# A change to a kernel

A Trainium2 kernel in raw Bass. Each change is traced through the code before it is run; then its result is given, and at the end why.

## The inputs

The reference program's inputs, by name, type and shape:

~~~text
x: float32 [8, 1024, 128]
adj: float32 [8, 1024, 1024]
L0_gnn_W_t: float32 [128, 128]
L0_gnn_b_t: float32 [128]
L0_gnn_W_h: float32 [128, 128]
L0_gnn_theta: float32 [128, 128]
L0_ffn_Wr: float32 [128, 8]
L0_ffn_W1s: float32 [128, 512]
L0_ffn_b1s: float32 [512]
L0_ffn_W2s: float32 [512, 128]
L0_ffn_b2s: float32 [128]
L0_ffn_W1p: float32 [8, 128, 512]
L0_ffn_b1p: float32 [8, 512]
L0_ffn_W2p: float32 [8, 512, 128]
L0_ffn_b2p: float32 [8, 128]
L1_gnn_W_lin: float32 [128, 128]
L1_gnn_b_lin: float32 [128]
L1_gnn_W_q: float32 [128, 128]
L1_gnn_W_k: float32 [128, 128]
L1_gnn_ln_g: float32 [128]
L1_gnn_ln_b: float32 [128]
L1_ffn_W_fx: float32 [512, 128]
L1_ffn_b_fx: float32 [512]
L1_ffn_W_x: float32 [512, 128]
L1_ffn_b_x: float32 [512]
L1_ffn_W_slice: float32 [64, 64]
L1_ffn_b_slice: float32 [64]
L1_ffn_temperature: float32 [1, 8, 1, 1]
L1_ffn_hy_in_w: float32 [1168, 512]
L1_ffn_hy_conv_w: float32 [640, 3]
L1_ffn_hy_conv_b: float32 [640]
L1_ffn_hy_dt_bias: float32 [8]
L1_ffn_hy_A_log: float32 [8]
L1_ffn_hy_D: float32 [8]
L1_ffn_hy_fcD_w: float32 [8, 512]
L1_ffn_hy_norm_w: float32 [512]
L1_ffn_hy_out_w: float32 [512, 512]
L1_ffn_out_w: float32 [128, 512]
L1_ffn_out_b: float32 [128]
~~~

## The kernel

This version passes the check below. Parts that the changes do not touch are left out, as marked.

~~~python
import concourse.bass as bass
from concourse import mybir
from contextlib import ExitStack
fp32 = mybir.dt.float32
fp32r = mybir.dt.float32r
ALU = mybir.AluOpType
ACT = mybir.ActivationFunctionType
AX = mybir.AxisListType
P = 128
B, N, D = 8, 1024, 128
T = N // P
HALF = 512
# ... lines 13 to 16 left out
G = 512
RT = G // P
TOK = B * N
TILES = TOK // P
SHARED = TOK // G
ROUTED = 2 * TOK // G + E_N - 1
# ... lines 23 to 25 left out
CAP = TOK + G
K_MAX = TOK // G
ROWS = E_N * CAP + E_N * G
NW, NR = 4, 6
i32, u32 = mybir.dt.int32, mybir.dt.uint32
class Chain:
    def __init__(self, eng, sem):
        self.eng, self.sem, self.base, self.n = eng, sem, 0, 0
# ... lines 34 to 38 left out
    def wait(self):
        self.eng.wait_ge(self.sem, self.base + self.n)
    def link(self, ins):
        self.step(ins)
        self.wait()
# ... lines 44 to 53 left out
def wait(eng, sem, value):
    if not isinstance(value, int) or value > 0:
        eng.wait_ge(sem, value)
def tiled(x):
    return x.rearrange("(t p) d -> p t d", p=P)
def transposes(pe, out, src, ident):
    last = []
    for t in range(T):
        mm = pe.transpose(out[:, t, :], src[:, t, :], ident[:, :])
# ... lines 63 to 65 left out
class LayerNorm:
# ... lines 67 to 75 left out
    def stats(self, dve, x, i, u):
        chain = Chain(dve, self.step)
        chain.at(3 * i)
        st, sums = self.st, self.sums
        for t in range(T):
            ins = dve.bn_stats(st[:, t, :], x[:, t, :])
        chain.link(ins)
        dve.tensor_tensor(sums[:, :, :], st[:, :, 1:3], st[:, :, 4:6], ALU.add)
        chain.link(dve.tensor_tensor(self.dm[:, :], st[:, :, 1], st[:, :, 4], ALU.subtract))
        dve.tensor_scalar(self.mean[u][:, :], sums[:, :, 0], 0.5, None, ALU.mult)
        dve.scalar_tensor_tensor(out=self.dm2[:, :], in0=self.dm[:, :], scalar=0.25, in1=self.dm[:, :],
                                 op0=ALU.mult, op1=ALU.mult)
        chain.link(dve.tensor_scalar(self.var[:, :], sums[:, :, 1], 1.0 / D, LN_EPS, ALU.mult, ALU.add))
        dve.tensor_tensor(self.ve[u][:, :], self.var[:, :], self.dm2[:, :], ALU.add).then_inc(self.var_ready, 1)
# ... lines 90 to 92 left out
    def apply(self, dve, x, xn, i, u):
        dve.wait_ge(self.rstd_ready, i + 1)
        for t in range(T):
            ins = dve.tensor_scalar(xn[:, t, :], x[:, t, :], self.mean[u][:, t:t + 1], self.rstd[u][:, t:t + 1],
                                    ALU.subtract, ALU.mult)
        return ins
def setup_stage(nc, ident, done_sems):
    with ExitStack() as ctx:
# ... lines 101 to 104 left out
        def _(pool):
            pool.memset(ident[:, :], 0.0).then_inc(zeroed, 1)
            pool.wait_ge(zeroed, 1)
            pool.affine_select(out=ident[:, :], in_=ident[:, :], compare_op=ALU.not_equal, fill=1.0,
                               base=0, pattern=[[-1, P]], channel_multiplier=1).then_inc(zeroed, 1)
            pool.wait_ge(zeroed, 2)
def front_stage(nc, x_in, x_mid, xT_all, sums, rows, ys, adjT, W_t, b_t, W_h, theta, Wr, blobs, b2_rows, ident, results, done_sems):
    with ExitStack() as ctx:
        sb = lambda name, shape, dt=fp32: ctx.enter_context(nc.sbuf_tensor("a_" + name, shape, dt))
        ps = lambda name, shape: ctx.enter_context(nc.psum_tensor("a_" + name, shape, fp32))
        def sem(name):
            done_sems.append(ctx.enter_context(nc.semaphore("a_" + name)))
            return done_sems[-1]
# ... lines 118 to 128 left out
        X = [sb(f"X{u}", [P, T, D]) for u in range(2)]
        R = [sb(f"R{u}", [P, T, D]) for u in range(2)]
# ... lines 131 to 166 left out
        hT = [carve(2, BLOB + u * FT * G, [FT, G]) for u in range(2)]
        b2s = carve(2, BLOB + 2 * FT * G, [D])
        xT = [carve(0, u * G, [G]) for u in range(3)]
        Y = [carve(0, (3 + u) * G, [RT, D]) for u in range(3)]
        Rr = [carve(0, (6 + u) * G, [RT, D]) for u in range(3)]
# ... lines 172 to 181 left out
        UP = [DG[:, f * G:(f + 1) * G] for f in range(2)]
        TX = AG[:, 0:G].rearrange("p (t n) -> p t n", t=RT)
        YB = [AG[:, G:2 * G].rearrange("p (t n) -> p t n", t=RT), TP[:, RT:2 * RT, :]]
        w_loaded, consts = sem("w_loaded"), sem("consts")
        x_loaded = [sem(f"x_loaded{u}") for u in range(2)]
        r_loaded = [sem(f"r_loaded{u}") for u in range(2)]
# ... lines 188 to 191 left out
        xn_ready, xnT_psum, xnT_ready = sem("xn_ready"), sem("xnT_psum"), sem("xnT_ready")
# ... lines 193 to 229 left out
        half = lambda h: slice(h * HALF, (h + 1) * HALF)
        mid_rows = x_mid.rearrange("b n d -> (b n) d")
        @block.sync
        def _(sp):
            sp.dma_start(X[0][:, :, :], tiled(x_in[0])).then_inc(x_loaded[0], 16)
            def load_x(i):
                wait(sp, xn_ready, i - 1)
                sp.dma_start(X[i % 2][:, :, :], tiled(x_in[i])).then_inc(x_loaded[i % 2], 16)
# ... lines 238 to 243 left out
            def store_mid(i):
                sp.wait_ge(out_ready, i + 1)
                sp.dma_start(tiled(x_mid[i]), R[i % 2][:, :, :]).then_inc(mid_stored, 16)
            def load_r(i):
# ... lines 248 to 250 left out
                sp.dma_start(R[i % 2][:, :, :], tiled(x_in[i])).then_inc(r_loaded[i % 2], 16)
# ... lines 252 to 259 left out
            load_x(1)
            load_adj(1)
            sp.wait_ge(consts, 10)
            for e in range(E_N):
                sp.dma_start(tiled(rows[E_N * CAP + e * G:E_N * CAP + (e + 1) * G, :]), zero[:, :, :]).then_inc(filled, 16)
            for i in range(B):
                if i + 2 < B:
                    load_adj(i + 2)
                    load_x(i + 2)
# ... lines 269 to 273 left out
            def load_shared(g):
# ... lines 275 to 281 left out
                sp.dma_start(Rr[g % 3], tiled(mid_rows[bass.ts(g, G), :])).then_inc(mid_loaded[g % 3], 16)
            def row_at(g):
                return sp.value_load(row_of[0:1, g - SHARED:g - SHARED + 1], min_val=0, max_val=ROWS - G)
            def load_rows(g):
                if g >= SHARED + NR:
                    sp.wait_ge(y_ready, g - NR + 1)
                sp.dma_start(rows_of(g), tiled(rows[bass.ds(row_at(g), G), :])).then_inc(rows_loaded[(g - SHARED) % NR], 16)
# ... lines 289 to 296 left out
            def store_y(g):
                sp.wait_ge(y_ready, g + 1)
                to = sums[bass.ts(g, G), :] if g < SHARED else ys[bass.ts(g - SHARED, G), :]
                sp.dma_start(tiled(to), Y[g % 3]).then_inc(y_stored[g % 3], 16)
# ... lines 301 to 316 left out
            for e in range(E_N):
                end = sp.value_load(end_of[0:1, e:e + 1], min_val=0, max_val=E_N * CAP)
                sp.dma_start(tiled(rows[bass.ds(end, G), :]), zero[:, :, :]).then_inc(filled, 16)
# ... lines 320 to 339 left out
        def _(pool):
            limit = pool.to_reg(ROWS - 1)
# ... lines 342 to 347 left out
            pool.iota(steps_i[:, :, :], pattern=[[0, E_N], [G, K_MAX]], base=0, channel_multiplier=0).then_inc(consts, 1)
# ... lines 349 to 359 left out
            def scatter(i, part):
# ... lines 361 to 363 left out
                for n in part:
                    k, t = divmod(n, T)
                    pool.indirect_dma_start(
                        rows, bass.IndirectOffsetOnAxis(ap=slots[:, k, T * i + t:T * i + t + 1], axis=0),
                        S[i % 3][k][:, t, :], None, bounds_check=limit).then_inc(sent[i % 3], 16)
# ... lines 369 to 386 left out
        def _(pe):
            def x_transposes(i):
                pe.wait_ge(xn_ready, i + 1)
                pe.wait_ge(deg_ready, i + 1)
                for mm in transposes(pe, TP, xn, ident):
                    mm.then_inc(xnT_psum, 1)
            def x2_transposes(r):
                pe.wait_ge(s_ready, 2 * r + 1)
                pe.wait_ge(H_ready, T * min(r + 2, B))
                wait(pe, rank_read, r)
                for t in range(T):
                    mm = pe.transpose(FG[:, t // 4, t % 4 * P:(t % 4 + 1) * P], S[r % 3][0][:, t, 0:D], ident[:, :])
                    if t % 4 == 3:
                        mm.then_inc(x2T_psum, 1)
            def out_transposes(i):
                pe.wait_ge(agg_ready, NH * i + NH)
                pe.wait_ge(xnT_ready, NH * min(i + 2, B))
                wait(pe, dif_ready, i)
                transposes(pe, TP, aggT[:, :].rearrange("p (t n) -> p t n", t=T), ident)[-1].then_inc(out_psum, 1)
# ... lines 406 to 436 left out
            def degree_transposes(i):
# ... lines 438 to 442 left out
                transposes(pe, TP, dpart[:, :].rearrange("p (t n) -> p t n", t=T), ident)[-1].then_inc(degT_psum, 1)
# ... lines 444 to 450 left out
            def row_transposes(g):
# ... lines 452 to 456 left out
                for t in range(RT):
                    mm = pe.transpose(TX[:, t, :], rows_of(g)[:, t, 0:D], ident[:, :])
# ... lines 459 to 530 left out
        def _(act):
# ... lines 532 to 551 left out
            def normalise_in(i):
                act.wait_ge(shift1, i + 1)
                wait(act, xnT_psum, NH * i)
                for t in range(T):
                    ins = act.activation(xn[:, t, :], X[i % 2][:, t, :], ACT.Identity, bias=shift[0][:, t:t + 1],
                                         scale=n1.rstd[i % 2][:, t:t + 1])
                ins.then_inc(xn_ready, 1)
            def normalise_mid(i):
# ... lines 560 to 562 left out
                for k in range(2):
                    for t in range(T):
                        ins = act.activation(S[i % 3][k][:, t, 0:D], R[i % 2][:, t, :], ACT.Identity,
# ... lines 566 to 619 left out
        def _(dve):
# ... lines 621 to 625 left out
            def stats_in(i):
                dve.wait_ge(x_loaded[i % 2], 16 * (i // 2 + 1))
                n1.stats(dve, X[i % 2], i, i % 2)
            def make_shift(n, k, i, done):
                dve.wait_ge(n.rstd_ready, i + 1)
                if i > 0:
                    if k == 0:
                        dve.wait_ge(xn_ready, i)
# ... lines 634 to 637 left out
            def read_degrees(i):
                dve.wait_ge(degT_psum, i + 1)
                link(dve.tensor_reduce(dsum[:, :], TP[:, :, :].rearrange("p t (g c) -> p t c g", c=32)[:, :, 0, :], AX.X, ALU.add))
                wait(dve, norm_ready, i)
                dve.tensor_scalar(deg[:, :], dsum[:, :], 1e-6, None, ALU.add).then_inc(deg_ready, 1)
            def read_transform(i):
                dve.wait_ge(norm_ready, i + 1)
                wait(dve, agg_psum, NH * i)
# ... lines 646 to 649 left out
            def finish(i):
# ... lines 651 to 659 left out
                dve.wait_ge(r_loaded[u], 16 * (i // 2 + 1))
# ... lines 661 to 665 left out
                link(dve.scalar_tensor_tensor(out=R[u][:, :, :], in0=O[:, :, :], scalar=0.0, in1=R[u][:, :, :],
                                              op0=ALU.max, op1=ALU.add))
                dve.wait_ge(E_ready, i + 1)
                dve.scalar_tensor_tensor(out=R[u][:, :, :], in0=E[:, :, :], scalar=-1.0, in1=R[u][:, :, :],
                                         op0=ALU.add, op1=ALU.add).then_inc(out_ready, 1)
                dve.wait_ge(out_ready, i + 1)
                n2.stats(dve, R[u], i, u)
            def choose(r):
                dve.wait_ge(logits_psum, r + 1)
                wait(dve, rank_psum, r)
                link(dve.tensor_copy(Lg[:, :, :], LG))
                for k in range(2):
                    if k == 0:
                        wait(dve, share_ready, r)
                    link(dve.tensor_reduce(top[k][:, :], Lg[:, :, :], AX.X, ALU.max))
                    link(dve.tensor_tensor(eq[:, :, :], Lg[:, :, :], wide(top[k][:, :]), ALU.is_equal))
                    link(dve.tensor_tensor(sc[:, :, :], eq[:, :, :], order[:, :, :], ALU.mult))
                    link(dve.tensor_reduce(best[:, :], sc[:, :, :], AX.X, ALU.max))
# ... lines 684 to 690 left out
            def place(r):
# ... lines 692 to 698 left out
                for k in range(2):
                    link(dve.tensor_tensor(chosen[:, :, :], by_tile(hot[k][:, :, :]), pos[:, :, :], ALU.mult))
                    link(dve.tensor_reduce(slot_f[:, k, T * r:T * r + T], chosen[:, :, :].rearrange("p e t -> p t e"), AX.X, ALU.add))
# ... lines 702 to 707 left out
            def make_table():
# ... lines 709 to 711 left out
                link(dve.tensor_reduce(n_groups[:, :], hit[:, :, :], AX.X, ALU.add))
# ... lines 713 to 715 left out
                dve.tensor_reduce(expert_f[:, :], past[:, :, :], AX.X, ALU.add)
                link(dve.tensor_tensor(passed[:, :, :], past[:, :, :], n_groups[:, :].unsqueeze(1).to_broadcast(
                    [P, ROUTED, E_N]), ALU.mult))
                link(dve.tensor_reduce(done_f[:, :], passed[:, :, :], AX.X, ALU.add))
# ... lines 720 to 722 left out
                dve.tensor_scalar(row_f[:, :], done_f[:, :], float(G), None, ALU.mult)
                link(dve.tensor_scalar(expert_f[:, :], expert_f[:, :], float(CAP), None, ALU.mult))
                dve.tensor_tensor(row_of[:, :], row_f[:, :], expert_f[:, :], ALU.add).then_inc(table_ready, 1)
            def make_results():
                dve.wait_ge(table_ready, 1)
                link(dve.tensor_copy(place_f[:, :, :], slot_f[:, :, :]))
                link(dve.tensor_scalar(step_up[:, 1:E_N], n_groups[:, 0:E_N - 1], float(G), float(-CAP), ALU.mult, ALU.add))
# ... lines 730 to 737 left out
            def read_y(g):
# ... lines 739 to 742 left out
                if g < SHARED:
                    dve.wait_ge(mid_loaded[u], ring_count(g))
                    dve.tensor_tensor(Y[u], YB[g % 2], Rr[u], ALU.add).then_inc(y_read, 1)
                    dve.wait_ge(y_read, g + 1)
                    dve.tensor_tensor(Y[u], Y[u], b2s.unsqueeze(1).to_broadcast([P, RT, D]), ALU.add).then_inc(y_ready, 1)
                else:
                    dve.tensor_tensor(Y[u], YB[g % 2], b2r[(g - SHARED) % NW].unsqueeze(1).to_broadcast([P, RT, D]), ALU.add).then_inc(y_read, 1)
                    dve.wait_ge(y_read, g + 1)
                    for t in range(RT):
                        ins = dve.tensor_scalar(Y[u][:, t, :], Y[u][:, t, :], rows_of(g)[:, t, D:D + 1], None, ALU.mult)
                    ins.then_inc(y_ready, 1)
            stats_in(0)
            make_shift(n1, 0, 0, shift1)
            read_degrees(0)
            stats_in(1)
            dve.wait_ge(w_loaded, 80)
            dve.wait_ge(consts, 10)
            dve.tensor_copy(order[:, :, :], order_i[:, :, :])
            dve.tensor_copy(steps[:, :, :], steps_i[:, :, :])
            dve.tensor_copy(group[:, :], group_i[:, :])
            dve.tensor_copy(first[:, :], first_i[:, :])
            link(dve.tensor_copy(base[:, :], first_i[:, :]))
            for i in range(B):
                if i + 1 < B:
                    make_shift(n1, 0, i + 1, shift1)
                read_transform(i)
                if i >= 1:
                    finish(i - 1)
                if i >= 2:
                    choose(i - 2)
                if i >= 1:
                    make_shift(n2, 1, i - 1, shift2)
                if i + 2 < B:
                    stats_in(i + 2)
                if i + 1 < B:
                    read_degrees(i + 1)
                if i >= 2:
                    place(i - 2)
            finish(B - 1)
            choose(B - 2)
            make_shift(n2, 1, B - 1, shift2)
            read_y(0)
            place(B - 2)
            read_y(1)
            read_y(2)
            choose(B - 1)
            read_y(3)
            place(B - 1)
            make_table()
            make_results()
            for g in range(4, GROUPS):
                if SHARED <= g + 2 < GROUPS:
                    copy_x(g + 2)
                read_y(g)
HEADS, HD = 4, D // 4
STEPS = NH * T
LEAD = 2
UNITS = STEPS + LEAD
ADJ_BUFS = 4
SIDE = {0: ("k1", 0), 1: ("q1", 0), 2: ("deg1", -1), 3: ("y0", -2), 5: ("y1", -2), 6: ("x0", 0), 7: ("x1", 0),
        8: ("xn0", 1), 9: ("xn1", 1), 10: ("deg0", 0), 11: ("q0", 1), 13: ("k0", 1)}
def is_graph(i):
    return 0 <= i < B
def side_counts():
    order = [(what, 0) for what in ("xn0", "xn1", "q0", "k0")]
    for i in range(B + 2):
        for n in range(STEPS):
            what, shift = SIDE.get(n, (None, 0))
            if what and is_graph(i + shift):
                order.append((what, i + shift))
    return {key: k + 1 for k, key in enumerate(order)}
def attention_gnn_stage(nc, x_in, ys, slots, kept, x_out, adjT, W_lin, b_lin, W_q, W_k, ln_g, ln_b, ident, done_sems):
    with ExitStack() as ctx:
        sb = lambda name, shape, dt=fp32: ctx.enter_context(nc.sbuf_tensor("c_" + name, shape, dt))
        ps = lambda name, shape: ctx.enter_context(nc.psum_tensor("c_" + name, shape, fp32))
        sem = lambda name: ctx.enter_context(nc.semaphore("c_" + name))
        W = sb("W", [P, 3, D])
        bias, gain, shift = sb("bias", [P, D]), sb("gain", [P, D]), sb("shift", [P, D])
        ones = sb("ones", [P, HD])
        power = sb("power", [P, T * HEADS])
# ... lines 823 to 830 stand in the diff
        deg, mask, raw = sb("deg", [P, T, HEADS]), sb("mask", [P, T, HEADS]), sb("raw", [P, T, HEADS])
        dis = [sb(f"dis{u}", [P, T, HEADS]) for u in range(2)]
        S = ps("S", [P, HEADS, HALF])
        YA = ps("YA", [P, NH, HALF])
# ... lines 835 to 845 stand in the diff
        ah_dve = sem("ah_dve")
        dg_psum, ds_ready, deg_ready, raw_ready = sem("dg_psum"), sem("ds_ready"), sem("deg_ready"), sem("raw_ready")
        qk_ready, xs_ready = sem("qk_ready"), sem("xs_ready")
        y_psum, yT_ready, yg_ready = sem("y_psum"), sem("yT_ready"), sem("yg_ready")
        shifted, out_ready = sem("shifted"), sem("out_ready")
        dve_step = sem("dve_step")
        block = ctx.enter_context(nc.Block())
        full = side_counts()
        by_head = lambda a: a.rearrange("p t (h c) -> p t h c", h=HEADS)
        quarter = lambda a: a.rearrange("p (t n) -> p t n", n=P)
        flat = lambda a: a.rearrange("p t d -> p (t d)")
        row = lambda b: b.rearrange("(a n) -> a n", a=1).to_broadcast([P, D])
        cols = lambda half: slice(half * HALF, (half + 1) * HALF)
        tiles = lambda half: slice(half * 4, half * 4 + 4)
        def wait_multiplied(eng, g):
            eng.wait_ge(ah_dve, g + 1)
        @block.sync
        def _(sp):
            for k, w in enumerate((W_q, W_k, W_lin)):
                sp.dma_start(W[:, k, :], w).then_inc(w_loaded, 16)
            for dst, src in ((bias, b_lin), (gain, ln_g), (shift, ln_b)):
                sp.dma_start(dst[:, :], row(src)).then_inc(w_loaded, 16)
            def load_adj(g):
                if g >= B * STEPS:
                    return
                i, n = divmod(g, STEPS)
                half, t = divmod(n, T)
                if g >= ADJ_BUFS:
# ... lines 874 to 890 stand in the diff
                    if n == 0 and is_graph(i + 1):
                        keep_x(i + 1)
# ... lines 893 to 899 stand in the diff
                        sp.dma_start(tiled(x_out[i - 2]), Y[:, :, :]).then_inc(stored, 16)
            sp.wait_ge(stored, 16 * B)
        @block.gpsimd
        def _(pool):
            for done in done_sems:
                pool.sem_clear(done)
            limit = pool.to_reg(ROUTED * G - 1)
            pool.memset(power[:, :], -0.5).then_inc(consts, 1)
            pool.memset(ones[:, :], 1.0).then_inc(consts, 1)
            pool.wait_ge(w_loaded, 96)
            pool.wait_ge(consts, 1)
            wide = lambda a: a[:, :].unsqueeze(1).to_broadcast([P, T, D])
            def root(i, half):
# ... lines 913 to 954 stand in the diff
            pe.wait_ge(consts, 2)
            def scores(i, n):
                g = STEPS * i + n
                half, t = divmod(n, T)
                if n == 0:
                    pe.wait_ge(qk_ready, 4 * i + 2)
                if n == T // 2:
                    pe.wait_ge(qk_ready, 4 * i + 3)
                if n == T:
                    pe.wait_ge(qk_ready, 4 * i + 4)
                wait(pe, att_ready, g)
                for h in range(HEADS):
                    rows = slice(h * HD, (h + 1) * HD)
                    mm = pe.matmul(S[:, h, :], K[rows, t * P:(t + 1) * P], Q[rows, cols(half)], start=True, stop=True)
                mm.then_inc(s_psum, 1)
            def products(i, n):
                half, t = divmod(n, T)
                if n == 0:
                    pe.wait_ge(xs_ready, 2 * i + 1)
                if n == T // 2:
                    pe.wait_ge(xs_ready, 2 * i + 2)
                if t == 0 and i > 0:
                    pe.wait_ge(yT_ready, NH * (i - 1) + half + 1)
                ah = AH[(STEPS * i + n) % UNITS]
                for h in range(HEADS):
                    mm = pe.matmul(YA[h * HD:(h + 1) * HD, half, :], XT[:, t, h * HD:(h + 1) * HD], ah[:, h, :],
                                   start=(t == 0), stop=(t == T - 1))
                mm.then_inc(y_psum, 1)
            def degrees(i, n):
                g = STEPS * i + n
                half, t = divmod(n, T)
                if t == 0:
                    wait(pe, ds_ready, NH * i + half)
                wait_multiplied(pe, g)
                ah = AH[g % UNITS]
                for h in range(HEADS):
                    mm = pe.matmul(DG[h * HD:(h + 1) * HD, :], ones[:, :], ah[:, h, :], start=(t == 0), stop=(t == T - 1))
                if t == T - 1:
                    mm.then_inc(dg_psum, 1)
            def side(what, i):
                count = full[what, i]
                wait(pe, side_free, count - 1)
                half = int(what[-1])
                if what[:-1] == "deg":
                    pe.wait_ge(ds_ready, NH * i + half + 1)
                    for c in range(4):
                        mm = pe.transpose(M[:, c * P:(c + 1) * P], DS[:, c * P:(c + 1) * P], ident[:, :])
                elif what[:-1] == "y":
                    pe.wait_ge(yT_ready, NH * i + half + 1)
                    for c in range(4):
                        mm = pe.transpose(M[:, c * P:(c + 1) * P], YT[:, (4 * half + c) * P:(4 * half + c + 1) * P], ident[:, :])
# ... lines 1006 to 1012 stand in the diff
                                       start=True, stop=True)
                else:
                    mm = pe.matmul(M[:, :], W[:, "qk".index(what[0]), :], xnT[:, cols(half)], start=True, stop=True)
                mm.then_inc(side_full, 1)
            for what in ("xn0", "xn1", "q0", "k0"):
                side(what, 0)
            for i in range(B + 2):
                for n in range(STEPS):
                    g = STEPS * i + n
                    if g >= UNITS and is_graph((g - UNITS) // STEPS):
                        products(*divmod(g - UNITS, STEPS))
                    if is_graph(i):
                        scores(i, n)
                    if g >= 2 and is_graph((g - 2) // STEPS):
                        degrees(*divmod(g - 2, STEPS))
                    what, shift_i = SIDE.get(n, (None, 0))
                    if what and is_graph(i + shift_i):
                        side(what, i + shift_i)
        @block.scalar
        def _(act):
            def copy_xnT(i, half):
                act.wait_ge(side_full, full[f"xn{half}", i])
                act.activation(xnT[:, cols(half)], M[:, :], ACT.Copy).then_inc(side_free, 1)
            def copy_qk(dst, i, name):
                act.wait_ge(side_full, full[name, i])
                act.activation(dst[:, cols(int(name[-1]))], M[:, :], ACT.Copy).then_inc(side_free, 1)
            def copy_Y(i, half):
                wait(act, side_full, full[f"y{half}", i - 1] if i > 0 else 0)
                act.wait_ge(y_psum, STEPS * i + T * half + T)
                act.activation(YT[:, cols(half)], YA[:, half, :], ACT.Copy).then_inc(yT_ready, 1)
            def copy_degrees(i, half):
                act.wait_ge(dg_psum, NH * i + half + 1)
                if half:
                    act.wait_ge(side_full, full["deg0", i])
                elif i > 0:
                    act.wait_ge(side_full, full["deg1", i - 1])
                act.activation(DS[:, :], DG[:, :], ACT.Copy).then_inc(ds_ready, 1)
            act.wait_ge(consts, 2)
            for half in range(NH):
                copy_xnT(0, half)
            copy_qk(Q, 0, "q0")
            copy_qk(K, 0, "k0")
            for i in range(B + 2):
                for n in range(STEPS):
                    g = STEPS * i + n
                    if is_graph(i):
                        act.wait_ge(s_psum, g + 1)
                        wait(act, y_psum, g - UNITS + 1)
                        act.activation(AH[g % UNITS][:, :, :], S[:, :, :], ACT.Sigmoid, scale=HD ** -0.5).then_inc(att_ready, 1)
                    if n == 0 and is_graph(i):
                        copy_qk(K, i, "k1")
                    if n == 1 and is_graph(i):
                        copy_qk(Q, i, "q1")
                    if n == 1 and is_graph(i - 1):
                        copy_degrees(i - 1, 1)
                    if n == 2 and is_graph(i - 2):
                        copy_Y(i - 2, 1)
                    if n == 9 and is_graph(i):
                        copy_degrees(i, 0)
                    if n == 10 and is_graph(i - 1):
                        copy_Y(i - 1, 0)
                    if is_graph(i + 1):
                        if n in (8, 9):
                            copy_xnT(i + 1, n - 8)
                        if n == 11:
                            copy_qk(Q, i + 1, "q0")
                        if n == 13:
                            copy_qk(K, i + 1, "k0")
        @block.vector
        def _(dve):
            chain = Chain(dve, dve_step)
            dve.wait_ge(w_loaded, 96)
            dve.wait_ge(consts, 2)
            def multiply(g):
                dve.wait_ge(adj_loaded[g % ADJ_BUFS], 16 * (g // ADJ_BUFS + 1))
                dve.wait_ge(att_ready, g + 1)
                ah = AH[g % UNITS]
# ... lines 1090 to 1100 stand in the diff
                wait(dve, raw_ready, 2 * i + half - 1)
                dve.tensor_scalar(deg[:, tiles(half), :], found, 1.1754944e-38, None, ALU.max).then_inc(deg_ready, 1)
                dve.tensor_scalar(mask[:, tiles(half), :], found, 0.0, None, ALU.is_gt).then_inc(side_free, 1)
            def scale_X(i, half):
                dve.wait_ge(raw_ready, 2 * i + half + 1)
                dve.wait_ge(side_free, full[f"deg{half}", i])
                d = dis[i % 2]
                chain.link(dve.tensor_tensor(d[:, tiles(half), :], raw[:, tiles(half), :], mask[:, tiles(half), :], ALU.mult))
                if i > 0:
                    dve.wait_ge(y_psum, STEPS * (i - 1) + T + 4 * half + 4)
                dve.tensor_tensor(by_head(XT[:, tiles(half), :]), by_head(XR[:, tiles(half), :]),
                                  d[:, tiles(half), :].unsqueeze(3).to_broadcast([P, 4, HEADS, HD]),
                                  ALU.mult).then_inc(xs_ready, 1)
            def scale_Y(i, half):
                dve.wait_ge(side_full, full[f"y{half}", i])
                if half == 0:
                    wait(dve, stored, 16 * i)
                dve.tensor_tensor(by_head(Y[:, tiles(half), :]), by_head(quarter(M[:, :])),
                                  dis[i % 2][:, tiles(half), :].unsqueeze(3).to_broadcast([P, 4, HEADS, HD]),
                                  ALU.mult).then_inc(side_free, 1)
            def stats_y(i):
                dve.wait_ge(side_free, full["y1", i])
                norm_y.stats(dve, Y, i, i % 2)
            def gain_Y(i):
                for t in range(T):
                    ins = dve.scalar_tensor_tensor(out=Y[:, t, :], in0=Y[:, t, :], scalar=norm_y.mean[i % 2][:, t:t + 1],
                                                   in1=gain[:, :], op0=ALU.subtract, op1=ALU.mult)
                ins.then_inc(yg_ready, 1)
            def finish(i):
                dve.wait_ge(yg_ready, i + 1)
                dve.wait_ge(shifted, i + 1)
                dve.wait_ge(norm_y.rstd_ready, i + 1)
                for t in range(T):
                    ins = dve.scalar_tensor_tensor(out=Y[:, t, :], in0=Y[:, t, :], scalar=norm_y.rstd[i % 2][:, t:t + 1],
                                                   in1=R[:, t, :], op0=ALU.mult, op1=ALU.add)
                ins.then_inc(out_ready, 1)
            def leak(a):
                return dve.scalar_tensor_tensor(out=a, in0=a, scalar=0.01, in1=a, op0=ALU.mult, op1=ALU.max)
            def leak_qk(dst, i, name):
                dve.wait_ge(side_free, full[name, i])
                leak(dst[:, cols(int(name[-1]))]).then_inc(qk_ready, 1)
            def make_X(i, half):
                dve.wait_ge(side_full, full[f"x{half}", i])
                wait(dve, xs_ready, 2 * i)
                dve.tensor_tensor(XR[:, tiles(half), :], quarter(M[:, :]), bias[:, :].unsqueeze(1).to_broadcast([P, 4, D]),
                                  ALU.add).then_inc(side_free, 1)
                dve.wait_ge(side_free, full[f"x{half}", i])
                chain.step(leak(flat(XR[:, tiles(half), :])))
            stats_x(0)
            apply_x(0)
            leak_qk(Q, 0, "q0")
            leak_qk(K, 0, "k0")
            for i in range(B + 2):
                for n in range(STEPS):
                    if n == 2 and is_graph(i - 1):
                        read_degrees(i - 1, 1)
                    if n == 3 and is_graph(i - 2):
                        scale_Y(i - 2, 0)
                    if n == 5 and is_graph(i - 2):
                        scale_Y(i - 2, 1)
                    if n in (6, 7) and is_graph(i):
                        make_X(i, n - 6)
                    if n == 10 and is_graph(i):
                        read_degrees(i, 0)
                    if is_graph(i):
                        multiply(STEPS * i + n)
                    if n == 0 and is_graph(i + 1):
                        stats_x(i + 1)
                    if n == 1 and is_graph(i):
                        leak_qk(K, i, "k1")
                    if n == 2 and is_graph(i):
                        leak_qk(Q, i, "q1")
                    if n == 4 and is_graph(i - 1):
                        scale_X(i - 1, 1)
                    if n == 4 and is_graph(i + 1):
                        apply_x(i + 1)
                    if n == 5 and is_graph(i - 2):
                        stats_y(i - 2)
                    if n == 8 and is_graph(i - 2):
                        gain_Y(i - 2)
# ... lines 1181 to 1188 left out
SH, SP_, G_N = 8, 64, 64
INNER = SH * SP_
KT = INNER // P
# ... lines 1192 to 1196 left out
def slicing_stage(nc, x_in, W_x, b_xT, W_sliceT, b_slice, temperature, W_fxT, b_fx, ident, SWT, ST, scratch):
    with ExitStack() as ctx:
        sb = lambda name, shape, dt=fp32: ctx.enter_context(nc.sbuf_tensor("s_" + name, shape, dt))
        ps = lambda name, shape: ctx.enter_context(nc.psum_tensor("s_" + name, shape, fp32))
        sem = lambda name: ctx.enter_context(nc.semaphore("s_" + name))
# ... lines 1202 to 1208 left out
        X = sb("X", [P, T, D])
# ... lines 1210 to 1221 left out
        w_loaded, consts, x_loaded = sem("w_loaded"), sem("consts"), sem("x_loaded")
        norm_in = LayerNorm(sb, sem)
        xn_ready, xnT_psum, xnT_ready = sem("xn_ready"), sem("xnT_psum"), sem("xnT_ready")
# ... lines 1225 to 1234 left out
        def _(sp):
# ... lines 1236 to 1243 left out
            def load_x(i):
                wait(sp, xn_ready, i)
                sp.dma_start(X[:, :, :], tiled(x_in[i])).then_inc(x_loaded, 16)
            load_x(0)
            load_x(1)
            with sp.Fori(2, B) as i:
                load_x(i)
        @block.gpsimd
        def _(pool):
# ... lines 1253 to 1260 left out
            norm_in.power(pool, power, 0, 0)
# ... lines 1262 to 1271 left out
            def body(i, u, first, last):
                for t in range(T):
# ... lines 1274 to 1279 left out
                    if t == 4 and not last:
                        norm_in.power(pool, power, i + 1, 1 - u)
# ... lines 1282 to 1285 left out
        def _(pe):
# ... lines 1287 to 1294 left out
            def xn_transposes(i, u):
                pe.wait_ge(xn_ready, i + 1)
                wait(pe, st_ready, i - 1)
                transposes(pe, TP, xn[u][:, :, 0:D], ident)[-1].then_inc(xnT_psum, 1)
# ... lines 1299 to 1306 left out
            def use(i, u, t, first=False):
                n = T * i + t
                pe.wait_ge(sw_ready, n + 1)
                if t == 0:
                    wait(pe, xs_ready, i)
# ... lines 1312 to 1317 left out
                wait(pe, swT_ready, n - 1)
                for k in range(KT):
                    mm = pe.transpose(SP_T[t % 2][:, k, :], flat[:, k * P:(k + 1) * P], ident[:, :])
                mm.then_inc(sw_used, 1)
            def xs_transposes(i):
# ... lines 1323 to 1325 left out
                for k in range(KT):
                    pe.transpose(TP[:, k, :], xs[:, k, 0:D], ident[:, :])
                for k in range(KT):
                    mm = pe.transpose(TP[0:1, KT + k, :], xs[:, k, D:D + 1], ident[:, :])
# ... lines 1330 to 1396 left out
        def _(dve):
            def norm_x(i, u):
                dve.wait_ge(x_loaded, 16 * i + 16)
                norm_in.stats(dve, X, i, u)
            def apply(i, u):
                norm_in.apply(dve, X, xn[u][:, :, 0:D], i, u).then_inc(xn_ready, 1)
# ... lines 1403 to 1407 left out
            apply(0, 0)
# ... lines 1409 to 1417 left out
            def lift(i, t):
                n, k = T * i + t, t % SW_BUFS
                dve.wait_ge(lg_psum, n + 2)
                wait(dve, sw_used, n + 1 - SW_BUFS)
                dve.tensor_tensor(SW[k][:, :, :], by_head(LG[t % 2][:, :]), by_head(bias[:, :]), ALU.add).then_inc(lg_read, 1)
                dve.wait_ge(lg_read, n + 2)
                wait(dve, centred, n - 1)
                dve.tensor_reduce(top[t % 2][:, :], SW[k][:, :, :], AX.X, ALU.max).then_inc(top_ready, 1)
            def invert(i, t):
                n, k = T * i + t, t % SW_BUFS
                dve.wait_ge(exp_ready, n + 1)
                wait(dve, inv_ready, n)
                chain.link(dve.tensor_reduce(total[:, :], SW[k][:, :, :], AX.X, ALU.add))
                wait(dve, sw_ready, n - 1)
                dve.reciprocal(inv[t % 2][:, :], total[:, :]).then_inc(inv_ready, 1)
            def slice_sums(i):
                dve.wait_ge(sw_used, T * i + T)
                wait(dve, xsT_psum, i)
# ... lines 1436 to 1439 left out
            def body(i, u, first, last):
                chain.at(SETUP_STEPS if first else T * i + 2 * (i - 1) - 1 + SETUP_STEPS)
                for t in range(T):
# ... lines 1443 to 1451 left out
                    if t == 5 and not last:
                        apply(i + 1, 1 - u)
# ... lines 1454 to 1458 left out
BP = B // 2
DTS = 2 * SH
def hydra_stage(nc, in_wT, conv_w, conv_b, dt_bias, A_log, Dp, fcD_wT, norm_w, hy_out_wT, out_wT, dA_rows, ident, ST, M):
    with ExitStack() as ctx:
        sb = lambda name, shape, dt=fp32: ctx.enter_context(nc.sbuf_tensor("h_" + name, shape, dt))
        sem = lambda name: ctx.enter_context(nc.semaphore("h_" + name))
# ... lines 1465 to 1474 left out
        XC = sb("XC", [P, KT, ROWS_ALL])
# ... lines 1476 to 1480 left out
        tmp = [M[0:DTS, k * ROWS_ALL:(k + 1) * ROWS_ALL] for k in range(6)]
        dA = tmp[5]
        decay = M[:, :].rearrange("p (j b l) -> p j b l", j=DTS, b=BP)
        mix = M[:, 0:SH * BP * G_N].rearrange("p (h b l) -> p h b l", h=SH, b=BP)
# ... lines 1485 to 1540 left out
        def _(pe):
# ... lines 1542 to 1557 left out
            for b in range(BP):
                if b >= 2:
                    pe.wait_ge(act_done, ACT_XTOK + b - 2)
                for k in range(KT):
                    mm = pe.transpose(K_[5 + b % 2][:, k * P:(k + 1) * P], XC[:, k, b * P:(b + 1) * P], ident[:, :])
# ... lines 1563 to 1571 left out
            for b in range(BP):
                mm = pe.transpose(K_[3][:, b * DTS:(b + 1) * DTS], dts[:, b * P:(b + 1) * P], ident[0:DTS, 0:DTS])
# ... lines 1574 to 1584 left out
            for k in range(KT):
                for q in range(2):
                    h = 2 * k + q
                    for b in range(B):
                        part = slice(b % 2 * G_N, (b % 2 + 1) * G_N)
                        at = (k % 2 * BP + b // 2) * G_N
                        mm = pe.matmul(K_[3 + k // 2 * 2 + b % 2][q * SP_:(q + 1) * SP_, at:at + G_N],
                                       xtok[part, b // 2, h * SP_:(h + 1) * SP_], mix[part, h, b // 2, :],
# ... lines 1593 to 1605 left out
            for b in range(B):
                bank = (4 + b) % 8
                for k in range(KT):
                    for q in range(2):
                        part = slice(q * SP_, (q + 1) * SP_)
                        mm = pe.matmul(K_[bank][part, k * D:(k + 1) * D], OT[part, k, b * G_N:(b + 1) * G_N],
                                       foldw[part, k, :], start=True, stop=True)
                mm.then_inc(pe_done, 1)
        @block.scalar
        def _(act):
# ... lines 1616 to 1649 left out
            for b in range(B):
                act.wait_ge(pe_done, PE_M + b)
                act.activation(M[:, b * KT * D:(b + 1) * KT * D], K_[(4 + b) % 8][:, :], ACT.Copy,
# ... lines 1653 to 1655 left out
        def _(dve):
# ... lines 1657 to 1661 left out
            dve.tensor_tensor(diag[:, :], ident[:, 0:G_N], ident[:, G_N:P], ALU.add)
# ... lines 1663 to 1707 left out
            for lo, step in ((0, 1), (half, -1)):
                r, d = inw[:, lo:lo + half], M[:, lo:lo + half]
# ... lines 1710 to 1722 left out
            for k, bank in enumerate((7, 0, 1, 2)):
                link(dve.scalar_tensor_tensor(out=XC[:, k, :], in0=K_[bank][:, :], scalar=Dc[:, k:k + 1], in1=XC[:, k, :],
                                              op0=ALU.add, op1=ALU.mult))
                for odd in range(2):
                    part = XC[:, k, :].rearrange("p (b q l) -> p b q l", b=BP, q=2)[:, :, odd, :]
                    y = K_[3 + k // 2 * 2 + odd][:, k % 2 * BP * G_N:(k % 2 + 1) * BP * G_N]
                    ins = dve.tensor_tensor(part, y.rearrange("p (b l) -> p b l", b=BP), part, ALU.add)
# ... lines 1730 to 1735 left out
            link(dve.tensor_reduce(m2[:, :], by_graph(sq), AX.X, ALU.add))
            done(dve.tensor_scalar(m2[:, :], m2[:, :], 1.0 / INNER, 1e-5, ALU.mult, ALU.add))
def deslicing_stage(nc, x_in, x_out, out_b, SWT, M):
    with ExitStack() as ctx:
        sb = lambda name, shape, dt=fp32: ctx.enter_context(nc.sbuf_tensor("o_" + name, shape, dt))
        sem = lambda name: ctx.enter_context(nc.semaphore("o_" + name))
        bias = sb("bias", [P, D])
        R = [sb(f"R{u}", [P, T, D]) for u in range(2)]
        OUT = [ctx.enter_context(nc.psum_tensor(f"o_OUT{u}", [P, T, D], fp32)) for u in range(2)]
        r_loaded = [sem(f"r_loaded{u}") for u in range(2)]
        out_psum, summed = sem("out_psum"), sem("summed")
        stored = sem("stored")
        block = ctx.enter_context(nc.Block())
        @block.sync
        def _(sp):
            sp.dma_start(bias[:, :], out_b.rearrange("(a n) -> a n", a=1).to_broadcast([P, D])).then_inc(r_loaded[0], 16)
            def load(i, u):
                sp.dma_start(R[u][:, :, :], tiled(x_in[i])).then_inc(r_loaded[u], 16)
            def body(i, u, first, last):
                sp.wait_ge(summed, 2 * i + 2)
                sp.dma_start(tiled(x_out[i]), R[u][:, :, :]).then_inc(stored, 16)
                if exists(i + 2):
                    sp.wait_ge(stored, 16 * i + 16)
# ... lines 1759 to 1762 left out
            sp.wait_ge(stored, 16 * B)
        @block.tensor
        def _(pe):
            mixed = M[:, :].rearrange("p (b k d) -> p b k d", b=B, k=KT)
# ... lines 1767 to 1775 left out
        def _(dve):
            def body(i, u, first, last):
                dve.wait_ge(r_loaded[u], 8 * (i - u) + (32, 16)[u])
                dve.tensor_tensor(R[u][:, :, :], R[u][:, :, :], bias[:, :].unsqueeze(1).to_broadcast([P, T, D]),
# ... lines 1780 to 1782 left out
                dve.tensor_tensor(R[u][:, :, :], R[u][:, :, :], OUT[u][:, :, :], ALU.add).then_inc(summed, 1)
            over_batches(dve, body)
def graph_transformer(nc, x, adjT, g0_W_t, g0_b_t, g0_W_h, g0_theta, Wr, expert_blobs, b2_rows,
# ... lines 1786 to 1793 left out
    ys = nc.dram_tensor("ys", [ROUTED * G, D], fp32).ap()
    kept = nc.dram_tensor("kept", [B, N, D], fp32).ap()
    done_sems = []
    dA_rows = nc.dram_tensor("dA_rows", [DTS, ROWS_ALL], fp32).ap()
    with ExitStack() as ctx:
        ident = ctx.enter_context(nc.sbuf_tensor("ident", [P, P], fp32))
        slots = ctx.enter_context(nc.sbuf_tensor("slots", [P, 2, TILES], u32))
        setup_stage(nc, ident, done_sems)
        front_stage(nc, x, stream[0], xT_all, sums, rows, ys, adjT, g0_W_t, g0_b_t, g0_W_h, g0_theta, Wr, expert_blobs,
                    b2_rows, ident, slots, done_sems)
        attention_gnn_stage(nc, sums.rearrange("(b n) d -> b n d", b=B), ys, slots, kept, stream[1], adjT,
                            g1_W_lin, g1_b_lin, g1_W_q, g1_W_k, g1_ln_g, g1_ln_b, ident, done_sems)
        SWT = ctx.enter_context(nc.sbuf_tensor("SWT", [P, B, T, KT, P], fp32))
        M = ctx.enter_context(nc.sbuf_tensor("M", [P, B * KT * D], fp32))
        ST = ctx.enter_context(nc.sbuf_tensor("ST", [P, KT, B, G_N], fp32))
        slicing_stage(nc, stream[1], W_x, b_xT, W_sliceT, b_slice, temperature, W_fxT, b_fx, ident, SWT, ST, M)
        hydra_stage(nc, hy_in_wT, hy_conv_w, hy_conv_b, hy_dt_bias, hy_A_log, hy_D, hy_fcD_wT, hy_norm_w, hy_out_wT,
                    out_wT, dA_rows, ident, ST, M)
        deslicing_stage(nc, stream[1], out, out_b, SWT, M)
# ... lines 1813 to 1851 left out
~~~

## The check

Each version is built for the chip and then run in the instruction-level simulator with its race detector on. The run must end, and the outputs must be finite and agree with the reference within bounds. A version can fail by a data race, a semaphore race, a deadlock, NaN or inf, wrong values, a read of memory that it has not written, or a refusal by the build. The simulator fills memory that was never written with NaN and refuses most reads of bytes that still belong to an earlier tile. The race detector takes semaphore waits and drains, with what follows from them, as order. Queue order serves between TensorE's matmuls and transposes, except in the row-tile case below; on another engine it does not order a compute instruction's write after an earlier compute instruction's read, whatever the distance. It also counts as data races, when nothing orders them, two engines on one PSUM bank and 32-partition quadrant, reads included; two matmuls from different row tiles of one tiling mode into one bank and quadrant; and two Pool instructions in which different Q7 cores both read or both write the same 16 partitions, the cores being counted from each operand's start partition. A wait on an engine's compute instruction covers its earlier compute instructions. Most reads of SBUF or PSUM bytes last written under another tensor's name are refused, padding included.

## Change 1, to the kernel above

~~~diff
--- before.py
+++ after.py
@@ -823,8 +823,8 @@
         AH = [sb(f"AH{r}", [P, HEADS, HALF]) for r in range(UNITS)]
         A = [sb(f"A{b}", [P, HALF]) for b in range(ADJ_BUFS)]
         Q, K = sb("Q", [P, N]), sb("K", [P, N])
-        X, Y, R = sb("X", [P, T, D]), sb("Y", [P, T, D]), sb("R", [P, T, D])
-        Gt = [sb(f"G{k}", [P, T, D]) for k in range(2)]
+        X = [sb(f"X{u}", [P, T, D]) for u in range(2)]
+        Y, R = sb("Y", [P, T, D]), sb("R", [P, T, D])
         xnT, YT = sb("xnT", [P, N]), sb("YT", [P, N])
         XR, XT = sb("XR", [P, T, D]), sb("XT", [P, T, D])
         DS = sb("DS", [P, HALF])
@@ -835,11 +835,13 @@
         DG = ps("DG", [P, HALF])
         M = ps("M", [P, HALF])
         w_loaded, consts = sem("w_loaded"), sem("consts")
-        x_loaded, r_loaded, stored = sem("x_loaded"), sem("r_loaded"), sem("stored")
+        x_loaded = [sem(f"x_loaded{u}") for u in range(2)]
+        r_loaded, stored = sem("r_loaded"), sem("stored")
         adj_loaded = [sem(f"adj_loaded{b}") for b in range(ADJ_BUFS)]
         norm_in = LayerNorm(lambda n, s: sb("i" + n, s), lambda n: sem("i" + n))
         norm_y = LayerNorm(lambda n, s: sb("y" + n, s), lambda n: sem("y" + n))
-        gathered, pair_ready, x_ready, x_kept = sem("gathered"), sem("pair_ready"), sem("x_ready"), sem("x_kept")
+        gathered = sem("gathered")
+        x_kept = [sem(f"x_kept{u}") for u in range(2)]
         xn_ready = sem("xn_ready")
         side_full, side_free = sem("side_full"), sem("side_free")
         s_psum, att_ready = sem("s_psum"), sem("att_ready")
@@ -874,17 +876,17 @@
                     wait_multiplied(sp, g - ADJ_BUFS)
                 sp.dma_start(A[g % ADJ_BUFS][:, :], adjT[i, t * P:(t + 1) * P, cols(half)]).then_inc(adj_loaded[g % ADJ_BUFS], 16)
             def load_x(i):
-                if i > 0:
-                    sp.wait_ge(side_full, full["xn1", i - 1])
-                sp.dma_start(X[:, :, :], tiled(x_in[i])).then_inc(x_loaded, 16)
+                if i >= 2:
+                    sp.wait_ge(side_full, full["xn1", i - 2])
+                sp.dma_start(X[i % 2][:, :, :], tiled(x_in[i])).then_inc(x_loaded[i % 2], 16)
             def keep_x(i):
-                sp.wait_ge(x_ready, i + 1)
-                sp.dma_start(tiled(kept[i]), X[:, :, :]).then_inc(x_kept, 16)
+                sp.wait_ge(gathered, 256 * i + 256)
+                sp.dma_start(tiled(kept[i]), X[i % 2][:, :, :]).then_inc(x_kept[i % 2], 16)
             load_x(0)
+            load_x(1)
             for g in range(2):
                 load_adj(g)
             keep_x(0)
-            load_x(1)
             for i in range(B + 2):
                 for n in range(STEPS):
                     load_adj(STEPS * i + n + 2)
@@ -893,7 +895,7 @@
                     if n == 2 and is_graph(i - 2):
                         wait(sp, out_ready, i - 2)
                         sp.dma_start(R[:, :, :], tiled(kept[i - 2])).then_inc(r_loaded, 16)
-                    if n == 11 and is_graph(i + 2):
+                    if n == 1 and is_graph(i + 2):
                         load_x(i + 2)
                     if n == 15 and is_graph(i - 2):
                         sp.wait_ge(out_ready, i - 1)
@@ -913,42 +915,33 @@
                 pool.wait_ge(deg_ready, 2 * i + half + 1)
                 pool.tensor_tensor(raw[:, tiles(half), :], deg[:, tiles(half), :], power[:, :].rearrange(
                     "p (t h) -> p t h", h=HEADS)[:, tiles(half), :], ALU.pow).then_inc(raw_ready, 1)
-            def gather(i, part):
+            def gather(i, k, part):
                 if is_graph(i):
-                    wait(pool, x_ready, i)
-                    for m in part:
-                        k, t = divmod(m, T)
+                    pool.wait_ge(x_loaded[i % 2], 16 * (i // 2 + 1))
+                    wait(pool, gathered, 256 * i + 128 * k)
+                    for t in part:
                         pool.indirect_dma_start(
-                            Gt[k][:, t, :], None, ys,
+                            X[i % 2][:, t, :], None, ys,
                             bass.IndirectOffsetOnAxis(ap=slots[:, k, T * i + t:T * i + t + 1], axis=0),
-                            bounds_check=limit).then_inc(gathered, 16)
-            def combine(i):
-                pool.wait_ge(gathered, 256 * i + 256)
-                pool.tensor_tensor(Gt[0][:, :, :], Gt[0][:, :, :], Gt[1][:, :, :], ALU.add).then_inc(pair_ready, 1)
-                pool.wait_ge(pair_ready, i + 1)
-                pool.wait_ge(x_loaded, 16 * i + 16)
-                pool.tensor_tensor(X[:, :, :], X[:, :, :], Gt[0][:, :, :], ALU.add).then_inc(x_ready, 1)
-            gather(0, range(16))
-            combine(0)
+                            bounds_check=limit, compute_op=ALU.add).then_inc(gathered, 16)
+            gather(0, 0, range(T))
+            gather(0, 1, range(T))
             norm_in.power(pool, power, 0, 0)
-            gather(1, range(16))
-            combine(1)
+            gather(1, 0, range(T))
+            gather(1, 1, range(T))
             for i in range(B + 2):
-                gather(i + 2, range(4))
                 if is_graph(i + 1):
                     norm_in.power(pool, power, i + 1, (i + 1) % 2)
                 if is_graph(i - 1):
                     root(i - 1, 1)
-                gather(i + 2, range(4, 8))
+                gather(i + 2, 0, range(T))
                 if is_graph(i - 2):
                     pool.wait_ge(r_loaded, 16 * (i - 1))
                     pool.tensor_tensor(R[:, :, :], R[:, :, :], wide(shift), ALU.add).then_inc(shifted, 1)
                     norm_y.power(pool, power, i - 2, i % 2)
-                gather(i + 2, range(8, 16))
                 if is_graph(i):
                     root(i, 0)
-                if is_graph(i + 2):
-                    combine(i + 2)
+                gather(i + 2, 1, range(T))
         @block.tensor
         def _(pe):
             pe.wait_ge(w_loaded, 96)
@@ -1006,7 +999,7 @@
                 elif what[:-1] == "xn":
                     pe.wait_ge(xn_ready, i + 1)
                     for c in range(4):
-                        mm = pe.transpose(M[:, c * P:(c + 1) * P], X[:, 4 * half + c, :], ident[:, :])
+                        mm = pe.transpose(M[:, c * P:(c + 1) * P], X[i % 2][:, 4 * half + c, :], ident[:, :])
                 elif what[:-1] == "x":
                     for c in range(4):
                         mm = pe.matmul(M[:, c * P:(c + 1) * P], xnT[:, (4 * half + c) * P:(4 * half + c + 1) * P], W[:, 2, :],
@@ -1090,11 +1083,11 @@
                 dve.tensor_tensor(ah[:, :, :], ah[:, :, :], A[g % ADJ_BUFS][:, :].unsqueeze(1).to_broadcast([P, HEADS, HALF]),
                                   ALU.mult).then_inc(ah_dve, 1)
             def stats_x(i):
-                dve.wait_ge(x_ready, i + 1)
-                norm_in.stats(dve, X, i, i % 2)
+                dve.wait_ge(gathered, 256 * i + 256)
+                norm_in.stats(dve, X[i % 2], i, i % 2)
             def apply_x(i):
-                dve.wait_ge(x_kept, 16 * i + 16)
-                norm_in.apply(dve, X, X, i, i % 2).then_inc(xn_ready, 1)
+                dve.wait_ge(x_kept[i % 2], 16 * (i // 2 + 1))
+                norm_in.apply(dve, X[i % 2], X[i % 2], i, i % 2).then_inc(xn_ready, 1)
             def read_degrees(i, half):
                 dve.wait_ge(side_full, full[f"deg{half}", i])
                 found = M[:, :].rearrange("p (c h k) -> p c h k", c=4, h=HEADS)[:, :, :, 0]
~~~

### Trace

1. The hunks in order.
   - SBUF: X becomes X[0], X[1]; Gt[0], Gt[1] are removed.
   - Semaphores: `x_loaded` and `x_kept` become pairs; `pair_ready` and `x_ready` go.
   - SP: `load_x` waits for `xn1` of i-2; `keep_x` waits on `gathered`; `load_x(1)` moves up front; the loop load moves from n == 11 to n == 1.
   - Pool: `gather(i, k, part)` accumulates straight into X[i % 2]; `combine` is gone and the call sites move.
   - PE: the xn transposes read X[i % 2].
   - DVE: `stats_x` waits on `gathered`; `apply_x` waits on `x_kept[i % 2]`.

2. Space and semaphore counts. One [P, T, D] fp32 tile is 8*128*4 = 4096 bytes per partition. Before, X, Y, R, G0, G1 took 20480; now X0, X1, Y, R take 16384. Semaphores before: x_loaded, gathered, pair_ready, x_ready, x_kept, five. After: two x_loaded, gathered, two x_kept, also five. Nothing grows, and the count that the `sem_clear` loop lives beside is unchanged.

3. Is the new operand legal? `compute_op=ALU.add` sits on `pool.indirect_dma_start`, with SBUF destination X[u][:, t, :], fp32 as is ys. The Trainium skill's DMA page puts accumulate and indirect DMAs on the GpSimd software path, and no cast or transpose is involved. The destination is [128, 128], one row per partition, each element named once. Repeated indices would matter for a scatter destination, but here the offset is on the source. Legal.

4. Can two accumulates meet on the same bytes? The same page warns that an accumulate reads its destination and writes it later, so another write in between is lost. The eight DMAs of one k use different t, hence disjoint columns. Between k = 0 and k = 1: `wait(pool, gathered, 256 * i + 128 * k)`.
   - Graph 0: k=0 issues 8*16 = 128; k=1 waits 128 and reaches 256.
   - Graph 1: k=0 waits 256, k=1 waits 384, end 512.
   - Graph 4: waits 1024 and 1152, end 1280.
   - Graph 7: waits 1792 and 1920, end 2048.

   Each wait equals everything issued so far, so no later DMA's partial increments can fill the count. The base write from `load_x` is covered by `x_loaded[i % 2]` at 16*(i//2+1): graphs 0 and 1 at 16, 2 and 3 at 32, 7 at 64. The loss the page warns of is excluded.

5. Can DVE or SP meet their `gathered` wait early? Both wait 256*i+256. Increments beyond that come from `gather(i + 1, 0, ...)`, which Pool issues only after its own wait for 256*(i+1). The value needs precisely graph i's sixteen DMAs. Closed for both readers.

6. Reuse of X[u]. Does `load_x(i)` overwrite bytes in use by graph i-2? It waits `full["xn1", i - 2]`. On PE xn1 follows xn0 and both follow `xn_ready`, and the wait covers earlier PE reads. `xn_ready` comes from `apply_x(i-2)`, which waited for `x_kept` and `rstd_ready`; stats on DVE had waited for all gathers. So the loader follows the gathers, statistics, store to kept, in-place normalise and transposes. Graphs 0 and 1 use untouched slots. The condition i >= 2 matches the two buffers.

7. Split semaphores. Does `x_loaded[0]` at 16 belong only to graph 0? The next increment comes from load_x(2), after the chain of step 6, which includes Pool's wait for graph 0. `x_kept[u]`: `keep_x(i+2)` waits on gathers that follow load_x(i+2), itself after apply_x(i) had waited. At most one DMA is in flight per semaphore between its waits. Values: x_kept[1] for graph 7 is 16*4 = 64, from keeps 1, 3, 5, 7. Consistent.

8. Do in-place writes on DVE follow the earlier reads? `apply_x` writes X[u], which `bn_stats` read. `chain.link(ins)` after the loop makes DVE wait for those reads, and `rstd_ready` follows later. The keep DMA's read is closed by `x_kept`. X[u] holds the gathered sum, complete under its own name, when first read.

9. The kept readback at n == 2: `sp.dma_start(R..., tiled(kept[i - 2]))`. For i=2 the out_ready wait is skipped (value 0). What orders it after keep_x(0)? load_x(2), at i=0 n=1, waited for xn1 of 0, which follows DVE's x_kept wait. For kept[7] at i=9, `load_x` stops at graph 7, whose wait covers only 5. However, apply_x(7) is at i=6, n=4 (after multiply(100)), and SP's last adjacency load, g=127, waits for multiply 123, count 124. DVE incremented that after its x_kept wait, so kept[7] has landed. kept[6] closes likewise with apply_x(6) at i=5.

10. Deadlock at start. SP issues weights, load 0, load 1, two adjacency loads, then waits for 256. Pool needs w_loaded and x_loaded[0], both issued, and does both passes. DVE's stats_x(0) meets 256; Pool's power(0) follows; apply_x(0) gets x_kept[0]=16 from keep_x(0). Pool then gathers graph 1 to 512 without needing DVE's loop. SP's keep_x(1) at i=0 n=0 passes, and at n=1 load_x(2) needs only xn1 of 0, a PE prologue item. No cycle.

11. A middle trip, i=3. Pool's power(4) needs stats_x(4) at DVE i=3 n=0, which needs gathered 1280: `gather(4, 1)` ended Pool's trip 2, after root(2, 0), whose deg_ready comes at DVE i=2 n=10, earlier. root(2, 1) needs DVE n=2. gather(5, 0) needs load_x(5), SP at n=1, waiting for xn1 of 3, done in trip 2. SP at n=0 waits in keep_x(4) for 1280, also from Pool's trip 2. SP reaches the R load at n=2 before Pool's r_loaded wait. norm_y.power(1) follows stats_y(1) at n=5; root(3, 0) uses n=10; gather(5, 1) then ends the trip. apply_x(4) at n=4 needs rstd from Pool's first item of this trip. Every dependency points backwards.

12. Last trips. At i=5 load_x(7) and gather(7, ...) run; at i=6 is_graph(8) is false, so loads and gathers stop, while keep_x(7), stats and apply finish. i=8 and 9 only drain R and Y. Pool then does no gather waits.

13. Order lost with the removed waits. `pair_ready` and `x_ready` ordered Pool's own adds and their readers; Gt has no remaining use. R, raw, rstd and power keep their waits on r_loaded, deg_ready and var_ready. In particular, DVE's scale_X(i-1, 1) at i n=4 precedes the deg_ready value for half 1 of graph i, so raw is not rewritten early.

14. Values. (x + g0) + g1 replaces x + (g0 + g1), an fp32 rounding difference. Every t of both k is covered by range(T), and `slots[:, k, T*i+t]` uses the same columns.

15. Weighing: no fault was found. The riskiest new access is the second accumulate into X[i % 2], closed by the wait for 256*i+128. Next is the kept[7] readback, closed through ah_dve. What remains is builder handling of the accumulating gather. The forecast is a pass.

Verdict before the run: it passes the check (chance of passing: 88 in 100).

### Result

The version passed the check. It also gave the right result on a Trainium2 chip.

## Why change 1 passed

A near version failed with a semaphore race:

~~~text
SemaphoreRace: Pool (I-8226) waits for semaphore $185 c_x_loaded >= 16, which can be met by SP (I-7820) (incremented it to 16) and also by SP (I-7821) (incremented it to 32): on hardware the wait may pass after either.
~~~

From that version to this one:

~~~diff
--- before.py
+++ after.py
@@ -836,9 +836,11 @@
         M = ps("M", [P, HALF])
         w_loaded, consts = sem("w_loaded"), sem("consts")
-        x_loaded, r_loaded, stored = sem("x_loaded"), sem("r_loaded"), sem("stored")
+        x_loaded = [sem(f"x_loaded{u}") for u in range(2)]
+        r_loaded, stored = sem("r_loaded"), sem("stored")
         adj_loaded = [sem(f"adj_loaded{b}") for b in range(ADJ_BUFS)]
         norm_in = LayerNorm(lambda n, s: sb("i" + n, s), lambda n: sem("i" + n))
         norm_y = LayerNorm(lambda n, s: sb("y" + n, s), lambda n: sem("y" + n))
-        gathered, x_kept = sem("gathered"), sem("x_kept")
+        gathered = sem("gathered")
+        x_kept = [sem(f"x_kept{u}") for u in range(2)]
         xn_ready = sem("xn_ready")
         side_full, side_free = sem("side_full"), sem("side_free")
@@ -877,8 +879,8 @@
                 if i >= 2:
                     sp.wait_ge(side_full, full["xn1", i - 2])
-                sp.dma_start(X[i % 2][:, :, :], tiled(x_in[i])).then_inc(x_loaded, 16)
+                sp.dma_start(X[i % 2][:, :, :], tiled(x_in[i])).then_inc(x_loaded[i % 2], 16)
             def keep_x(i):
                 sp.wait_ge(gathered, 256 * i + 256)
-                sp.dma_start(tiled(kept[i]), X[i % 2][:, :, :]).then_inc(x_kept, 16)
+                sp.dma_start(tiled(kept[i]), X[i % 2][:, :, :]).then_inc(x_kept[i % 2], 16)
             load_x(0)
             load_x(1)
@@ -916,5 +918,5 @@
             def gather(i, k, part):
                 if is_graph(i):
-                    pool.wait_ge(x_loaded, 16 * i + 16)
+                    pool.wait_ge(x_loaded[i % 2], 16 * (i // 2 + 1))
                     wait(pool, gathered, 256 * i + 128 * k)
                     for t in part:
@@ -1085,5 +1087,5 @@
                 norm_in.stats(dve, X[i % 2], i, i % 2)
             def apply_x(i):
-                dve.wait_ge(x_kept, 16 * i + 16)
+                dve.wait_ge(x_kept[i % 2], 16 * (i // 2 + 1))
                 norm_in.apply(dve, X[i % 2], X[i % 2], i, i % 2).then_inc(xn_ready, 1)
             def read_degrees(i, half):
~~~

The easiest place to break is the start. SP now issues `load_x(0)` and `load_x(1)` back to back, since `if i >= 2` gives neither a wait, so two loads are in flight together. The near version counted both on one `x_loaded`. Its message says that Pool's wait for 16 can be met by SP (I-7820) or SP (I-7821); only `load_x` increments `x_loaded`, so the counts 16 and 32 make these the loads of graphs 0 and 1.

The rule comes from the message and the Trainium skill's DMA page: two DMAs in flight must not share a semaphore when a wait counts only one of them, because one's early engine completions can fill the other's count. Here that would let the accumulating gather into X[0] start before its base had landed.

`x_loaded[i % 2]` with `16 * (i // 2 + 1)` separates them. The next increment of `x_loaded[0]` comes from `load_x(2)`, which waits for `full["xn1", 0]`, hence for graph 0's gathers, which follow Pool's wait.

In the kernel before the change, `load_x(1)` came after `keep_x(0)`, whose `x_ready` wait followed Pool's `pool.wait_ge(x_loaded, 16 * i + 16)`, so one `x_loaded` was enough.

The accumulates are safe too: `wait(pool, gathered, 256 * i + 128 * k)` equals all that was issued before, so the second pass meets no unfinished first pass.

The trace in hindsight. The forecast was right. Step 7 decided it, by showing that each `x_loaded[u]` and `x_kept[u]` has one DMA in flight up to its wait; step 4 closed the accumulates. Step 15 ranks the second accumulate as riskiest, while the near version broke at the load semaphore.

Step 12 is false in "i=8 and 9 only drain R and Y": at i=8 graph 7 still has `read_degrees(7, 1)`, `root(7, 1)`, `scale_X(7, 1)` and products for steps 112 to 125, and at i=9 the products for steps 126 and 127. Its gather claim stands.

Steps 6, 8 and 11 rest partly on the left-out body of `LayerNorm.power` for the `rstd_ready` link. The result settles that, and step 15's doubt about the builder's handling of the accumulating gather; the chip run also gave right values.

To carry over. When a load is double buffered and two DMAs can now be in flight before the first wait, check that each slot has its own semaphore, or that each wait counts both DMAs, and that the semaphore's next increment is ordered after the wait on the previous one or after the increments which that wait counted.
